# A change to a kernel

A Trainium2 kernel in raw Bass. Each change is traced through the code before it is run; then its result is given, and at the end why.

## The inputs

From the reference program:

~~~python
kernel_name = 'mk_vit_tower_d1_tok_img768_r4_97742f'
~~~

The reference program's inputs, by name, type and shape:

~~~text
x: float32 [64, 4, 137, 137]
L0_tok_W: float32 [192, 676]
L0_tok_b: float32 [192]
L0_tok_pos_emb: float32 [121, 192]
L0_attn_Wq: float32 [192, 192]
L0_attn_Wk: float32 [192, 192]
L0_attn_bk: float32 [192]
L0_attn_Wv: float32 [192, 192]
L0_attn_bv: float32 [192]
L0_attn_gq: float32 [192]
L0_attn_gk: float32 [192]
L0_attn_Wo: float32 [192, 192]
L0_attn_bo: float32 [192]
L0_ffn_Wr: float32 [8, 192]
L0_ffn_W1: float32 [8, 768, 192]
L0_ffn_b1: float32 [8, 768]
L0_ffn_W2: float32 [8, 192, 768]
L0_ffn_b2: float32 [8, 192]
L0_ffn_sW1: float32 [768, 192]
L0_ffn_sb1: float32 [768]
L0_ffn_sW2: float32 [192, 768]
L0_ffn_sb2: float32 [192]
~~~

## The kernel

This version passes the check below. Parts that the changes do not touch are left out, as marked.

~~~python
from contextlib import ExitStack
import concourse.bass as bass
from concourse import mybir
F32 = mybir.dt.float32
F32R = mybir.dt.float32r
U32 = mybir.dt.uint32
ALU = mybir.AluOpType
ACT = mybir.ActivationFunctionType
AX = mybir.AxisListType.X
P = 128
B = 64
N = 121
T = B * N
D = 192
DH = D // 2
NH = 12
HD = 16
NG = NH // 4
NE = 8
H = 768
MH = H // P
KE = 6
EPS = 1e-5
# ... lines 24 to 38 left out
C_TRI = C_ID + P
# ... lines 40 to 45 left out
class Image:
    def __init__(self, q, off, least=None):
        self.q, self.off = q, off
        self.fixed = least is None
        self.least = 4 * (q if self.fixed else least) + off
        self.n = 4 * q + off
        self.m4, self.m2, self.pair = off % 4, off % 2, (off // 2) % 2
        self.quad = q + off // 4
        self.half = 2 * q + off // 2
    def valid(self):
        return not self.fixed or 0 <= self.n < B
    def since(self, k):
        assert self.fixed or self.least >= k
        return self.least >= k
class Slot:
    def __init__(self, q, off, least=None):
        self.fixed = least is None
        self.least = 2 * (q if self.fixed else least) + off
        self.n = 2 * q + off
        self.par = off % 2
        self.half = q + off // 2
        self.routed = self.least < NSLOT
        self.k = self.n - NSLOT
        self.khalf = self.half - NSLOT // 2
        self.wn = self.n if self.routed else NSLOT
        self.wpar = self.par if self.routed else 0
        self.whalf = self.half if self.routed else NSLOT // 2
        self.rows = P if self.routed else SE
        self.cols = GROUPS * self.rows
    def valid(self):
        return not self.fixed or 0 <= self.n < NALL
    def weights(self):
        return self.least <= NSLOT
    def since(self, k):
        assert self.fixed or self.least >= k or not self.routed or k > NSLOT
        return self.least >= k
    def tokens(self, rows):
        return rows[bass.ds(self.k * (SR * GROUPS), SR * GROUPS), :].rearrange("(p g) d -> p g d", g=GROUPS)
def build(nc, a):
    ctx = ExitStack()
    with ctx:
        def sb(name, shape, dt=F32, c=ctx):
            return c.enter_context(nc.sbuf_tensor(name, shape, dt))
# ... lines 89 to 94 stand in the diff
        h2_rows = nc.dram_tensor("h2_rows", [T, D], F32, kind="Internal").ap()
        meta_rows = nc.dram_tensor("meta_rows", [T, 4], F32, kind="Internal").ap()
        consts = sb("consts", [P, C_END])
        ident = consts[:, C_ID:C_ID + P]
        tri = consts[0:N, C_TRI:C_TRI + N]
        identr = sb("identr", [P, P], F32R)
        ones = sb("ones", [P, P])
        cmask = sb("cmask", [N, 2, 2, NE])
# ... lines 103 to 114 left out
        cnt = sb("cnt", [P, NE])
# ... lines 116 to 124 left out
        we = sb("we", [P, KE, D], F32, one)
        wqkv = sb("wqkv", [DH + 1, 2, 3 * D], F32, one)
        wo = sb("wo", [DH + 1, 2, D], F32, one)
        wr = sb("wr", [DH, 2, NE], F32, one)
        gains = sb("gains", [P, 2, NG], F32, one)
        gain = sb("gain", [P, NG], F32, one)
        posb = sb("posb", [N, 2, D], F32, one)
        mhalf = sb("mhalf", [N, 2], F32, one)
        xin = sb("xin", [P, 2, KE, N], F32, one)
        h = sb("h", [N, 2, D], F32, one)
        xln = sb("xln", [N, 2, D], F32, one)
        hx = sb("hx", [N, 4, D], F32, one)
# ... lines 137 to 140 left out
        stq = sb("stq", [N, 2, 2, 6], F32, one)
        mvq = sb("mvq", [N, 2, 2, 2], F32, one)
        veq = sb("veq", [N, 2, 2], F32, one)
        rsq = sb("rsq", [N, 2, 2], F32, one)
        st2 = sb("st2", [N, 2, 6], F32, one)
        mv2 = sb("mv2", [N, 2, 2], F32, one)
        ve2 = sb("ve2", [N, 2, 1], F32, one)
        rs2 = sb("rs2", [N, 2, 1], F32, one)
        xlnT = sb("xlnT", [DH + 1, 2, 2, N], F32, one)
        qpad = sb("qpad", [N, 2, NH, 32], F32, one)
        kpad = sb("kpad", [N, 2, NH, 32], F32, one)
        qT = sb("qT", [P, 2, NG, N], F32, one)
        kT = sb("kT", [P, 2, NG, N], F32, one)
        vsb = sb("vsb", [N, 2, D], F32, one)
        vn = sb("vn", [N, 2, D], F32, one)
        negmax = sb("negmax", [N, 2, NH], F32, one)
        rowsum = sb("rowsum", [N, 2, NH], F32, one)
        rinv = sb("rinv", [N, 2, NH], F32, one)
        probs = sb("probs", [N, 2, NH, N], F32, one)
        osb = sb("osb", [N, 2, D], F32, one)
        oT = sb("oT", [DH + 1, 2, 2, N], F32, one)
        h2 = sb("h2", [N, 2, D], F32, one)
        xf = sb("xf", [N, 4, D], F32, one)
        xfT = sb("xfT", [DH, 2, 2, N], F32, one)
        lg = sb("lg", [N, 2, 2, NE], F32, one)
# ... lines 166 to 168 left out
        mask = sb("mask", [N, 2, 2, NE], F32, one)
        place = sb("place", [N, 2, 2, NE], F32, one)
# ... lines 171 to 189 left out
        st_h2 = [sem(f"st_h2{i}") for i in range(2)]
        st_xf = [sem(f"st_xf{i}") for i in range(4)]
        st_meta = [sem(f"st_meta{i}") for i in range(2)]
        scat = [sem(f"scat{i}") for i in range(4)]
        ps_emb, ps_q, ps_k, ps_av, ps_qk, ps_v, ps_sc, ps_oT, ps_xfT, ps_xlnT, ps_wo, ps_lg, ps_pre = (
            sem(n) for n in ("ps_emb", "ps_q", "ps_k", "ps_av", "ps_qk", "ps_v", "ps_sc", "ps_oT", "ps_xfT",
                             "ps_xlnT", "ps_wo", "ps_lg", "ps_pre"))
        sb_q, sb_k, sb_o, sb_v, sb_oT, sb_xfT, sb_xlnT, exps = (
            sem(n) for n in ("sb_q", "sb_k", "sb_o", "sb_v", "sb_oT", "sb_xfT", "sb_xlnT", "exps"))
        d_ln1, d_qk, d_max, d_v, d_ln2, d_lg, d_route = (
            sem(n) for n in ("d_ln1", "d_qk", "d_max", "d_v", "d_ln2", "d_lg", "d_route"))
        p_rs1, p_rsq, p_rs2, p_hx = (sem(n) for n in ("p_rs1", "p_rsq", "p_rs2", "p_hx"))
        dve_passed, pool_passed = sem("dve_passed"), sem("pool_passed")
        init_v, init_p = sem("init_v"), sem("init_p")
        ps_cnt, d_tab, st_zero = sem("ps_cnt"), sem("d_tab"), sem("st_zero")
# ... lines 205 to 211 left out
        LN1, QKN, LN2, ROUTE = 5, 7, 5, 15
        def phase1_over(eng):
# ... lines 214 to 216 left out
            for i in range(2):
                eng.wait_ge(st_h2[i], 16 * B // 2)
                eng.wait_ge(st_meta[i], 16 * B // 4)
            eng.wait_ge(exps, NH * B)
            eng.wait_ge(sb_xfT, B)
            eng.wait_ge(ps_cnt, 1)
            eng.wait_ge(d_route, ROUTE * B // 2)
            eng.wait_ge(p_rs2, B)
# ... lines 225 to 238 left out
        def phase2_sp(sp):
            sp.wait_ge(d_tab, TAB)
            sp.wait_ge(init_p, 7)
            for i in range(4):
                sp.wait_ge(scat[i], 32 * B // 4)
# ... lines 244 to 248 left out
            for i in range(4):
                sp.wait_ge(st_xf[i], 16 * B // 4)
            for i in range(2):
                sp.wait_ge(st_h2[i], 16 * B // 2)
                sp.wait_ge(st_meta[i], 16 * B // 4)
# ... lines 254 to 258 left out
            def step(at):
# ... lines 260 to 298 left out
                elif s.valid():
# ... lines 300 to 307 left out
                        .then_inc(ld_b2[s.par], 16)
                if s.valid() and not s.routed:
                    if s.since(NSLOT + 2):
                        sp.wait_ge(d_out, 2 * (s.k - 2) + 2)
                    sp.dma_start(acc[:, s.par], s.tokens(h2_rows)).then_inc(ld_h2[s.par], 16)
            slots(sp, step)
            for i in range(2):
# ... lines 315 to 321 stand in the diff
                s = at(1)
                if s.valid():
                    pe.wait_ge(sb_T, 3 * s.n + 3)
                    pe.wait_ge(w1_hi, 3 * s.wn + 3)
                    pe.wait_ge(w1_lo, 2 * s.wn + 2)
                    for m in range(MH):
                        if m >= 3:
                            pe.wait_ge(sb_h, MH * s.n + m - 2)
                        elif s.since(1):
                            pe.wait_ge(sb_h, MH * (s.n - 1) + m + 4)
                        for n, (wt, c) in enumerate(((w1h, 2), (w1h, 1), (w1h, 0), (w1l, 1), (w1l, 0))):
                            mm = pe.matmul(banks[m % 3][:, 0:s.cols], wt[:, s.wpar, c * H + m * P:c * H + (m + 1) * P],
                                           xT[:, s.par, c, 0:s.cols], start=n == 0, stop=n == 4)
                        mm.then_inc(ps_h, 1)
                s = at(2)
                if s.valid():
                    pe.wait_ge(d_xs, 2 * s.n + 2)
                    for c in range(3):
                        if s.since(1):
                            pe.wait_ge(sb_T, 3 * (s.n - 1) + c + 1)
                        for g in range(GROUPS):
                            mm = pe.transpose(banks[5 + c][:, g * s.rows:(g + 1) * s.rows].bitcast(F32R),
                                              xsplit[0:s.rows, g, c * P:(c + 1) * P], identr[0:s.rows, 0:s.rows])
                        mm.then_inc(ps_T, 1)
                s = at(0)
                if s.valid():
# ... lines 348 to 350 left out
                    for g in range(GROUPS):
# ... lines 352 to 354 left out
                        for ht, wt in ((hl, w2h), (hh, w2l), (hh, w2h)):
                            for k in range(MH):
                                mm = pe.matmul(banks[3 + g // 2][0:s.rows, (g % 2) * D:(g % 2 + 1) * D],
# ... lines 358 to 360 left out
                        if g % 2:
                            mm.then_inc(ps_y, 1)
            slots(pe, step)
        def phase2_act(act):
            phase1_over(act)
            def step(at):
# ... lines 367 to 376 left out
                def w2_high(n):
                    s = at(1)
                    if s.valid() and s.weights():
# ... lines 380 to 384 left out
                        half = W2C // 2
                        act.activation(w2h[:, s.par, n * half:(n + 1) * half], w2raw[:, n * half:(n + 1) * half],
                                       ACT.Copy).then_inc(w2_hi, 1)
                def relu(m):
                    s = at(1)
                    if s.valid():
# ... lines 391 to 397 left out
                        act.activation(hf[:, m % 2, 0:s.cols], banks[m % 3][:, 0:s.cols], ACT.Relu,
                                       bias=b1[:, s.wpar, m:m + 1]).then_inc(sb_h, 1)
# ... lines 400 to 406 left out
                if s.valid():
                    for c in range(3):
# ... lines 409 to 411 left out
                        act.activation(xT[:, s.par, c, 0:s.cols], banks[5 + c][:, 0:s.cols], ACT.Copy).then_inc(sb_T, 1)
                if s.valid() and not s.routed:
                    act.wait_ge(d_idx, 5 * s.k + 5)
                    act.activation(gate[:, s.par, 1], gate[:, s.par, 0], ACT.Exp).then_inc(a_gate, 1)
            slots(act, step)
        def phase2_pool(pool):
            phase1_over(pool)
            def step(at):
                def low(s, done, high, highs, raw, hi, lo, cols):
                    for i in range(2):
                        cut = slice(i * cols, (i + 1) * cols)
                        pool.wait_ge(high, highs * s.n + (highs if i else 1))
                        pool.tensor_tensor(lo[:, s.par, cut], raw[:, cut], hi[:, s.par, cut].bitcast(F32),
                                           ALU.subtract).then_inc(done, 1)
# ... lines 426 to 436 left out
                if s.valid() and not s.routed:
# ... lines 438 to 443 left out
                    pool.sem_inc(pool_passed, 1)
# ... lines 445 to 450 left out
            slots(pool, step)
        def phase2_dve(dve):
            dve.tensor_copy(identr[:], ident).then_inc(init_v, 1)
            done = [0]
            def chain(ins):
                ins.then_inc(d_tab, 1)
                done[0] += 1
# ... lines 458 to 464 stand in the diff
            chain(dve.tensor_reduce(nsl[:], tcmp[:], AX, ALU.add))
            chain(dve.tensor_tensor(tcum[:], consts[0:1, C_LE:C_END].rearrange("p (e f) -> p e f", e=NE),
                                    nsl[0:1].unsqueeze(1).broadcast_to([1, NE, NE]), ALU.mult))
            chain(dve.tensor_reduce(cum[:], tcum[:], AX, ALU.add))
            chain(dve.tensor_scalar(step8[:], nsl[:], -float(TS), float(CAP), ALU.mult, ALU.add))
            chain(dve.tensor_tensor(past[:], slot_no.unsqueeze(2).broadcast_to([1, NSLOT, NE]),
                                    cum[:].unsqueeze(1).broadcast_to([1, NSLOT, NE]), ALU.is_ge))
            chain(dve.tensor_tensor(tmul[:], past[:], step8[0:1].unsqueeze(1).broadcast_to([1, NSLOT, NE]), ALU.mult))
            chain(dve.tensor_reduce(tsum[:, 0], tmul[:, :, 0:NE - 1], AX, ALU.add))
            chain(dve.scalar_tensor_tensor(out=tsum[:, 1], in0=slot_no, scalar=float(TS), in1=tsum[:, 0],
                                           op0=ALU.mult, op1=ALU.add))
            chain(dve.tensor_scalar(tsum[:, 2], past[:, :, NE - 1], -1.0, 1.0, ALU.mult, ALU.add))
            chain(dve.tensor_tensor(tsum[:, 3], tsum[:, 1], tsum[:, 2], ALU.mult))
            chain(dve.tensor_reduce(tsum[:, 4], past[:, :, 0:NE - 1], AX, ALU.add))
            chain(dve.tensor_copy(table[:, 0], tsum[:, 3]))
            chain(dve.tensor_copy(table[:, 1], tsum[:, 4]))
            assert done[0] == TAB
            phase1_over(dve)
            def step(at):
                def split_h(m):
                    s = at(1)
                    if s.valid():
# ... lines 487 to 492 left out
                        dve.tensor_tensor(hl[:, s.par, m, 0:s.cols], hf[:, m % 2, 0:s.cols],
                                          hh[:, s.par, m, 0:s.cols].bitcast(F32), ALU.subtract).then_inc(d_h, 1)
# ... lines 495 to 497 left out
                if s.valid():
                    dve.wait_ge(ld_xr[s.par], 16 * s.half + 16)
# ... lines 500 to 503 left out
                    dve.tensor_tensor(xsplit[:, :, D:2 * D], xr[:, s.par], xsplit[:, :, 0:D].bitcast(F32),
                                      ALU.subtract).then_inc(d_xs, 1)
# ... lines 506 to 508 left out
                if s.valid() and not s.routed:
                    base = 3 * s.k
                    dve.wait_ge(a_gate, s.k + 1)
                    dve.tensor_scalar(gate[:, s.par, 2], gate[:, s.par, 1], 1.0, None, ALU.add).then_inc(d_gate, 1)
# ... lines 513 to 518 left out
                if s.valid() and not s.routed:
# ... lines 520 to 523 left out
                    for k in range(2):
                        for g in range(GROUPS):
                            if k:
                                dve.wait_ge(d_acc, base + g + 1)
                            dve.scalar_tensor_tensor(out=acc[:, s.par, g], in0=ye[:, s.par, k, g],
                                                     scalar=gate[:, s.par, 3 + k, g:g + 1], in1=acc[:, s.par, g],
                                                     op0=ALU.mult, op1=ALU.add).then_inc(d_acc, 1)
                s = at(2)
                if s.valid() and not s.routed:
# ... lines 533 to 539 left out
                    dve.tensor_tensor(behind[:], behind[:],
                                      step8[0:SR, 0:regions].unsqueeze(1).unsqueeze(1).broadcast_to(shape),
                                      ALU.mult).then_inc(d_idx, 1)
                    dve.wait_ge(d_idx, base + 2)
                    dve.tensor_reduce(moved[:], behind[:], AX, ALU.add).then_inc(d_idx, 1)
                    dve.wait_ge(d_idx, base + 3)
                    dve.tensor_tensor(gidx[:, s.par], mrow[:, s.par, :, 2:4], moved[:], ALU.subtract).then_inc(d_idx, 1)
                    dve.tensor_tensor(gate[:, s.par, 0], mrow[:, s.par, :, 1], mrow[:, s.par, :, 0],
                                      ALU.subtract).then_inc(d_idx, 1)
                s = at(0)
                if s.valid():
                    dve.wait_ge(ld_b2[s.wpar], 16 * s.whalf + 16)
                    if s.since(2):
                        dve.wait_ge(st_y[s.par], 16 * s.half)
                    r = P if s.routed else SR
                    for j in range(2):
                        dve.wait_ge(ps_y, 2 * s.n + j + 1)
                        dve.tensor_tensor(ysb[0:r, s.par, 2 * j:2 * j + 2],
                                          banks[3 + j][0:r, 0:2 * D].rearrange("p (g d) -> p g d", g=2),
                                          b2[0:r, s.wpar].unsqueeze(1).broadcast_to([r, 2, D]), ALU.add)\
                            .then_inc(d_y, 1)
                if s.valid() and not s.routed:
                    dve.wait_ge(d_acc, 8 * s.k + 8)
                    for j in range(2):
                        dve.wait_ge(d_y, 2 * s.n + j + 1)
                        y = ysb[0:SR, s.par, 2 * j:2 * j + 2]
                        dve.scalar_tensor_tensor(out=y, in0=y, scalar=MOE_SCALE, in1=acc[:, s.par, 2 * j:2 * j + 2],
                                                 op0=ALU.mult, op1=ALU.add).then_inc(d_out, 1)
# ... lines 568 to 582 left out
        def _(sp):
            for to, of in ((we, a["we"]), (wqkv, a["wqkv"]), (wo, a["wo"]), (wr, a["wr"]), (gains, a["gains"]),
                           (posb, a["posb"]), (consts, a["consts"])):
                sp.dma_start(to[:], of).then_inc(ld_w, 16)
            def step(at, u):
                b = at(4)
                if b.valid():
                    if b.since(2):
# ... lines 591 to 597 stand in the diff
                    sp.wait_ge(d_ln2, LN2 * b.n + LN2)
                    sp.dma_start(xf_rows[bass.ds(b.n * N, N), :], xf[:, b.m4]).then_inc(st_xf[b.m4], 16)
                b = at(-4)
                if b.valid() and u % 2 == 0:
                    sp.wait_ge(d_route, ROUTE * b.half + ROUTE)
                    sp.dma_start(meta_rows[bass.ds(b.n * N, 2 * N), :].rearrange("(j p) c -> p j c", j=2),
                                 meta[:, b.pair]).then_inc(st_meta[b.pair], 16)
# ... lines 605 to 607 left out
        def _(pe):
            def transposes(out, of, width, n):
                for t in range(n):
                    last = pe.transpose(out[0:width, t * N:(t + 1) * N], of[:, t * width:(t + 1) * width],
                                        ident[0:N, 0:N])
                return last
            pe.wait_ge(ld_w, 16 * NW1)
            pe.wait_ge(init_v, 1)
            pe.wait_ge(init_p, 7)
            def step(at, u):
# ... lines 618 to 670 stand in the diff
                    pe.wait_ge(sb_k, b.n + 1)
                    for r in range(4):
# ... lines 673 to 718 stand in the diff
        def _(act):
            def copy(out, ps):
                return act.activation(out, ps, ACT.Copy)
# ... lines 722 to 784 stand in the diff
        def _(pool):
            pool.memset(ones[:], 1.0).then_inc(init_p, 1)
            pool.memset(qpad[:], 0.0).then_inc(init_p, 1)
            pool.memset(kpad[:], 0.0).then_inc(init_p, 1)
            pool.wait_ge(init_p, 3)
            pool.memset(xlnT[DH:DH + 1], 1.0).then_inc(init_p, 1)
            pool.wait_ge(init_p, 4)
            pool.memset(oT[DH:DH + 1], 1.0).then_inc(init_p, 1)
            pool.wait_ge(init_p, 5)
            pool.memset(mhalf[:], -0.5).then_inc(init_p, 1)
# ... lines 795 to 800 stand in the diff
                    if b.since(2):
                        pool.wait_ge(d_ln1, LN1 * (b.n - 2) + 5)
                    pool.tensor_tensor(rs1[:, b.m2], ve1[:, b.m2], mhalf[:, 0:1], ALU.pow).then_inc(p_rs1, 1)
                b = at(1)
                if b.valid():
                    pool.wait_ge(d_qk, QKN * b.n + 5)
                    pool.tensor_tensor(rsq[:, b.m2], veq[:, b.m2], mhalf[:], ALU.pow).then_inc(p_rsq, 1)
                b = at(2)
                if b.valid():
                    pool.wait_ge(d_ln1, LN1 * b.n + LN1)
                    if b.since(4):
                        pool.wait_ge(d_ln2, LN2 * (b.n - 4) + 1)
                    pool.tensor_tensor(hx[:, b.m4], h[:, b.m2], xln[:, b.m2], ALU.add).then_inc(p_hx, 1)
                b = at(-4)
                if b.valid():
                    pool.wait_ge(d_route, ROUTE * b.half + ROUTE)
                    pool.sem_inc(pool_passed, 1)
                    for k in range(2):
                        pool.indirect_dma_start(
# ... lines 820 to 829 stand in the diff
        def _(dve):
            dve.wait_ge(ld_w, 16 * NW1)
            dve.scalar_tensor_tensor(out=gain[:], in0=gains[:, 0], scalar=HSCALE, in1=gains[:, 1],
                                     op0=ALU.mult, op1=ALU.mult).then_inc(init_v, 1)
            dve.tensor_tensor(posb[:, 0], posb[:, 0], posb[:, 1], ALU.add).then_inc(init_v, 1)
            dve.memset(cmask[:, 0, 0], 0.0).then_inc(init_v, 1)
            dve.wait_ge(init_v, 3)
            dve.wait_ge(init_p, 7)
            def norm_stats(b, src, s, mv, ve, done, base):
                dve.bn_stats(s, src).then_inc(done, 1)
                dve.wait_ge(done, base + 1)
                dve.sem_inc(dve_passed, 1)
                dve.bn_aggr(mv, s).then_inc(done, 1)
                dve.wait_ge(done, base + 2)
                dve.tensor_scalar(ve, mv[:, 1:2], EPS, None, ALU.add).then_inc(done, 1)
            def step(at, u):
                def maxima(r):
                    b = at(0)
                    if not b.valid():
                        return
                    dve.wait_ge(ps_sc, 4 * b.n + r + 1)
# ... lines 851 to 857 stand in the diff
                    dve.wait_ge(exps, NH * b.n + NH)
                    dve.reciprocal(rinv[:, b.m2], rowsum[:, b.m2]).then_inc(d_v, 1)
                    dve.wait_ge(d_v, 2 * b.n + 1)
                    dve.wait_ge(sb_v, b.n + 1)
                    if b.since(2):
                        dve.wait_ge(ps_av, b.n - 1)
# ... lines 864 to 891 stand in the diff
                    dve.wait_ge(p_rs1, b.n + 1)
                    if b.since(2):
# ... lines 894 to 904 stand in the diff
                    for j in range(2):
                        dve.tensor_tensor(picked[:, pp, j], hot[:, pp, j],
                                          place[:, pp, j].unsqueeze(1).broadcast_to([N, 2, NE]), ALU.mult)\
                            .then_inc(d_route, 1)
                    dve.wait_ge(d_route, base + 13)
                    if b.since(4):
                        dve.wait_ge(st_meta[pp], 16 * (b.quad))
                        dve.wait_ge(scat[b.m4], 32 * (b.quad))
                        dve.wait_ge(scat[b.m4 + 1], 32 * (b.quad))
                    dve.tensor_reduce(meta[:, pp, :, 2:4], picked[:, pp], AX, ALU.add).then_inc(d_route, 1)
                    dve.wait_ge(d_route, base + 14)
# ... lines 916 to 946 stand in the diff
                    dve.sem_inc(dve_passed, 1)
                    for j in range(2):
                        dve.max(top[:, pp, j], lg[:, pp, j]).then_inc(d_route, 1)
                    dve.wait_ge(d_route, base + 2)
                    dve.sem_inc(dve_passed, 1)
                    for j in range(2):
                        dve.max_index(topi[:, pp, j], top[:, pp, j], lg[:, pp, j]).then_inc(d_route, 1)
                    if b.since(5):
                        dve.wait_ge(st_meta[pp], 16 * (b.quad))
                    dve.tensor_copy(meta[:, pp, :, 0:2], top[:, pp, :, 0:2]).then_inc(d_route, 1)
                    dve.wait_ge(d_route, base + 4)
                    for j in range(2):
                        dve.tensor_tensor(hot[:, pp, j],
                                          consts[0:N, C_IOTA:C_IOTA + NE].unsqueeze(1).broadcast_to([N, 2, NE]),
                                          topi[:, pp, j, 0:2].unsqueeze(2).broadcast_to([N, 2, NE]),
                                          ALU.is_equal).then_inc(d_route, 1)
                    dve.wait_ge(d_route, base + 7)
                    dve.tensor_tensor(mask[:, pp], hot[:, pp, :, 0], hot[:, pp, :, 1], ALU.add).then_inc(d_route, 1)
                    dve.wait_ge(d_route, base + 8)
                    dve.tensor_tensor(cmask[:, pp, 1], cmask[:, pp, 0], mask[:, pp, 0], ALU.add).then_inc(d_route, 1)
# ... lines 967 to 981 stand in the diff
    import numpy as np
    import concourse.bacc as bacc
    from concourse.bass_utils import run_bass_kernel_spmd
    def f(name):
        return np.asarray(inputs[name])
    x = np.pad(f("x"), ((0, 0), (0, 0), (3, 3), (3, 3))).reshape(B, 4, 11, 13, 11, 13)
    x = x.transpose(0, 1, 3, 5, 2, 4).reshape(B, 676, N)
    x = np.pad(x, ((0, 0), (0, KE * P - 676), (0, 0))).reshape(B, KE, P, N).transpose(0, 2, 1, 3)
    we = np.pad(f("L0_tok_W").T, ((0, KE * P - 676), (0, 0))).reshape(KE, P, D).transpose(1, 0, 2)
    def with_bias(weight, bias):
        t = np.zeros((DH + 1, 2, weight.shape[0]), weight.dtype)
        t[0:DH] = weight.T.reshape(2, DH, -1).transpose(1, 0, 2)
        t[DH, 1] = bias
        return t
    wqkv = np.concatenate([with_bias(f("L0_attn_Wq"), np.zeros(D, np.float32)),
                           with_bias(f("L0_attn_Wk"), f("L0_attn_bk")),
                           with_bias(f("L0_attn_Wv"), f("L0_attn_bv"))], axis=2)
    wr = f("L0_ffn_Wr").T.reshape(2, DH, NE).transpose(1, 0, 2)
    gains = np.zeros((P, 2, NG), np.float32)
    for j, name in enumerate(("L0_attn_gq", "L0_attn_gk")):
        gains.reshape(4, 32, 2, NG)[:, 0:HD, j] = f(name).reshape(NG, 4, HD).transpose(1, 2, 0)
    posb = np.stack([f("L0_tok_pos_emb"), np.broadcast_to(f("L0_tok_b"), (N, D))], axis=1)
# ... lines 1004 to 1012 left out
    consts[:, C_TRI:C_TRI + P] = np.triu(np.ones((P, P)), 1)
# ... lines 1014 to 1028 left out
~~~

## The check

Each version is built for the chip and then run in the instruction-level simulator with its race detector on. The run must end, and the outputs must be finite and agree with the reference within bounds. A version can fail by a data race, a semaphore race, a deadlock, NaN or inf, wrong values, a read of memory that it has not written, or a refusal by the build. The simulator fills memory that was never written with NaN and refuses most reads of bytes that still belong to an earlier tile. The race detector takes semaphore waits and drains, with what follows from them, as order. Queue order serves between TensorE's matmuls and transposes, except in the row-tile case below; on another engine it does not order a compute instruction's write after an earlier compute instruction's read, whatever the distance. It also counts as data races, when nothing orders them, two engines on one PSUM bank and 32-partition quadrant, reads included; two matmuls from different row tiles of one tiling mode into one bank and quadrant; and two Pool instructions in which different Q7 cores both read or both write the same 16 partitions, the cores being counted from each operand's start partition. A wait on an engine's compute instruction covers its earlier compute instructions. Most reads of SBUF or PSUM bytes last written under another tensor's name are refused, padding included.

## Change 1, to the kernel above

~~~diff
--- before.py
+++ after.py
@@ -89,6 +89,10 @@
         def sem(name):
             return ctx.enter_context(nc.semaphore(name))
         banks = [ctx.enter_context(nc.psum_tensor(f"bank{i}", [P, 512], F32)) for i in range(8)]
+        wo_ps, emb_ps = banks[6][0:N, 0:D], banks[6][0:N, D:2 * D]
+        lg_ps, pre_ps = banks[6][0:N, 2 * D:2 * D + NE], banks[6][0:N, 2 * D + NE:2 * D + 3 * NE]
+        v_ps, o_ps = banks[7][0:N, 0:D], banks[7][0:N, D:2 * D]
+        cnt_ps = banks[7][:, 2 * D:2 * D + NE]
         xs_rows = nc.dram_tensor("xs_rows", [NE * CAP, D], F32, kind="Internal").ap()
         y_rows = nc.dram_tensor("y_rows", [NSLOT * TS, D], F32, kind="Internal").ap()
         xf_rows = nc.dram_tensor("xf_rows", [T, D], F32, kind="Internal").ap()
@@ -315,7 +319,7 @@
                 sp.wait_ge(st_y[i], 16 * NALL // 2)
         def phase2_pe(pe):
             pe.wait_ge(d_route, ROUTE * B // 2)
-            pe.matmul(banks[1][:, 320:320 + NE], ones[0:N, :], cmask[:, 0, 0], start=True, stop=True).then_inc(ps_cnt, 1)
+            pe.matmul(cnt_ps, ones[0:N, :], cmask[:, 0, 0], start=True, stop=True).then_inc(ps_cnt, 1)
             phase1_over(pe)
             pe.wait_ge(init_v, 4)
             def step(at):
@@ -458,7 +462,7 @@
                 dve.wait_ge(d_tab, done[0])
             slot_no = consts[0:1, C_SLOT:C_SLOT + NSLOT]
             dve.wait_ge(ps_cnt, 1)
-            chain(dve.tensor_copy(cnt[:], banks[1][:, 320:320 + NE]))
+            chain(dve.tensor_copy(cnt[:], cnt_ps))
             chain(dve.tensor_tensor(zrow[:], cnt[0:1, :], consts[0:1, C_CAP:C_CAP + NE], ALU.add))
             chain(dve.tensor_tensor(tcmp[:], cnt[:].unsqueeze(2).broadcast_to([P, NE, NTHR]),
                                     consts[:, C_THR:C_THR + NTHR].unsqueeze(1).broadcast_to([P, NE, NTHR]), ALU.is_gt))
@@ -591,7 +595,7 @@
                         sp.wait_ge(ps_emb, b.n - 1)
                     sp.dma_start(xin[:, b.m2], a["x"][bass.ds(b.n, 1)].rearrange("o p k n -> p (o k) n"))\
                         .then_inc(ld_x[b.m2], 16)
-                b = at(-1)
+                b = at(-2)
                 if b.valid():
                     sp.wait_ge(d_ln2, LN2 * b.n + 1)
                     sp.dma_start(h2_rows[bass.ds(b.n * N, N), :], h2[:, b.m2]).then_inc(st_h2[b.m2], 16)
@@ -618,53 +622,29 @@
                 b = at(0)
                 if b.valid():
                     pe.wait_ge(d_qk, QKN * b.n + QKN)
-                    transposes(banks[2], qpad[:, b.m2].rearrange("p h c -> p (h c)"), P, NG).then_inc(ps_q, 1)
-                    pe.wait_ge(sb_v, b.n + 1)
-                    transposes(banks[3], kpad[:, b.m2].rearrange("p h c -> p (h c)"), P, NG).then_inc(ps_k, 1)
+                    transposes(banks[4], qpad[:, b.m2].rearrange("p h c -> p (h c)"), P, NG).then_inc(ps_q, 1)
+                    pe.wait_ge(sb_xlnT, min(b.n + 2, B) if b.fixed else b.n + 2)
+                    if b.since(2):
+                        pe.wait_ge(sb_oT, b.n - 1)
+                    transposes(banks[5], kpad[:, b.m2].rearrange("p h c -> p (h c)"), P, NG).then_inc(ps_k, 1)
+                b = at(-2)
+                if b.valid():
+                    pe.wait_ge(sb_oT, b.n + 1)
+                    if b.since(1):
+                        pe.wait_ge(sb_xfT, b.n)
+                    for t in range(2):
+                        mm = pe.matmul(wo_ps, oT[:, b.m2, t, :], wo[:, t, :], start=t == 0, stop=t == 1)
+                    mm.then_inc(ps_wo, 1)
                 b = at(2)
                 if b.valid():
-                    if b.since(4):
-                        pe.wait_ge(d_ln2, LN2 * (b.n - 4) + 1)
-                    elif b.since(1):
-                        pe.wait_ge(sb_xlnT, b.n)
+                    if b.since(1):
+                        pe.wait_ge(d_ln1, LN1 * (b.n - 1) + 1)
+                    if b.since(5):
+                        pe.wait_ge(sb_xfT, b.n - 4)
                     pe.wait_ge(ld_x[b.m2], 16 * b.half + 16)
                     for k in range(KE):
-                        mm = pe.matmul(banks[0][0:N, 0:D], xin[:, b.m2, k, :], we[:, k, :], start=k == 0, stop=k == KE - 1)
+                        mm = pe.matmul(emb_ps, xin[:, b.m2, k, :], we[:, k, :], start=k == 0, stop=k == KE - 1)
                     mm.then_inc(ps_emb, 1)
-                b = at(-4)
-                if b.valid() and u % 2 == 0:
-                    pe.wait_ge(d_route, ROUTE * b.half + 10)
-                    out = banks[1][0:N, 304:304 + 2 * NE]
-                    pe.matmul(out, ones[0:N, 0:N], cmask[:, b.pair].rearrange("p j e -> p (j e)"), start=True, stop=False)
-                    pe.matmul(out, tri, mask[:, b.pair].rearrange("p j e -> p (j e)"), start=False, stop=True)\
-                        .then_inc(ps_pre, 1)
-                b = at(-1)
-                if b.valid():
-                    pe.wait_ge(d_v, 2 * b.n + 2)
-                    pe.wait_ge(exps, NH * b.n + NH)
-                    if at(0).valid():
-                        pe.wait_ge(sb_k, b.n + 2)
-                    for hd in range(NH):
-                        mm = pe.matmul(banks[3][0:N, hd * HD:(hd + 1) * HD], probs[:, b.m2, hd, :],
-                                       vn[:, b.m2, hd * HD:(hd + 1) * HD], start=True, stop=True)
-                    mm.then_inc(ps_av, 1)
-                b = at(1)
-                if b.valid():
-                    pe.wait_ge(sb_xlnT, b.n + 1)
-                    if b.since(1):
-                        pe.wait_ge(sb_q, NG * b.n)
-                    for t in range(2):
-                        mm = pe.matmul(banks[2][0:N, 0:2 * D], xlnT[:, b.m2, t, :], wqkv[:, t, 0:2 * D],
-                                       start=t == 0, stop=t == 1)
-                    mm.then_inc(ps_qk, 1)
-                    if b.since(2):
-                        pe.wait_ge(sb_o, b.n - 1)
-                    elif b.since(1):
-                        pe.wait_ge(sb_k, b.n)
-                    for t in range(2):
-                        mm = pe.matmul(banks[3][0:N, 0:D], xlnT[:, b.m2, t, :], wqkv[:, t, 2 * D:3 * D],
-                                       start=t == 0, stop=t == 1)
-                    mm.then_inc(ps_v, 1)
                 b = at(0)
                 if b.valid():
                     pe.wait_ge(sb_q, NG * b.n + NG)
@@ -673,46 +653,62 @@
                         if b.since(1):
                             pe.wait_ge(exps, NH * (b.n - 1) + NG * (r + 1))
                         for t in range(NG):
-                            mm = pe.matmul(banks[4 + r][0:N, t * N:(t + 1) * N], kT[32 * r:32 * r + HD, b.m2, t, :],
+                            mm = pe.matmul(banks[r][0:N, t * N:(t + 1) * N], kT[32 * r:32 * r + HD, b.m2, t, :],
                                            qT[32 * r:32 * r + HD, b.m2, t, :], start=True, stop=True)
                         mm.then_inc(ps_sc, 1)
+                b = at(-4)
+                if b.valid() and u % 2 == 0:
+                    pe.wait_ge(d_route, ROUTE * b.half + 10)
+                    pe.matmul(pre_ps, ones[0:N, 0:N], cmask[:, b.pair].rearrange("p j e -> p (j e)"), start=True, stop=False)
+                    pe.matmul(pre_ps, tri, mask[:, b.pair].rearrange("p j e -> p (j e)"), start=False, stop=True)\
+                        .then_inc(ps_pre, 1)
+                b = at(1)
+                if b.valid():
+                    pe.wait_ge(sb_xlnT, b.n + 1)
+                    if b.since(1):
+                        pe.wait_ge(sb_q, NG * b.n)
+                    for t in range(2):
+                        mm = pe.matmul(banks[4][0:N, 0:2 * D], xlnT[:, b.m2, t, :], wqkv[:, t, 0:2 * D],
+                                       start=t == 0, stop=t == 1)
+                    mm.then_inc(ps_qk, 1)
+                    if b.since(1):
+                        pe.wait_ge(sb_v, b.n)
+                    for t in range(2):
+                        mm = pe.matmul(v_ps, xlnT[:, b.m2, t, :], wqkv[:, t, 2 * D:3 * D],
+                                       start=t == 0, stop=t == 1)
+                    mm.then_inc(ps_v, 1)
+                b = at(2)
+                if b.valid():
+                    pe.wait_ge(d_ln1, LN1 * b.n + LN1)
+                    transposes(banks[5][:, 2 * N:], xln[:, b.m2], DH, 2).then_inc(ps_xlnT, 1)
+                b = at(-2)
+                if b.valid():
+                    pe.wait_ge(d_ln2, LN2 * b.n + LN2)
+                    if at(2).valid():
+                        pe.wait_ge(d_ln1, LN1 * at(2).n + 1)
+                    transposes(banks[6], xf[:, b.m4], DH, 2).then_inc(ps_xfT, 1)
                 b = at(-1)
                 if b.valid():
+                    pe.wait_ge(d_v, 2 * b.n + 2)
+                    pe.wait_ge(exps, NH * b.n + NH)
+                    if b.since(1):
+                        pe.wait_ge(sb_o, b.n)
+                    for hd in range(NH):
+                        mm = pe.matmul(o_ps[:, hd * HD:(hd + 1) * HD], probs[:, b.m2, hd, :],
+                                       vn[:, b.m2, hd * HD:(hd + 1) * HD], start=True, stop=True)
+                    mm.then_inc(ps_av, 1)
+                b = at(-2)
+                if b.valid():
+                    pe.wait_ge(sb_xfT, b.n + 1)
+                    if b.since(1):
+                        pe.wait_ge(d_lg, b.n)
+                    for t in range(2):
+                        mm = pe.matmul(lg_ps, xfT[:, b.m2, t, :], wr[:, t, :], start=t == 0, stop=t == 1)
+                    mm.then_inc(ps_lg, 1)
+                b = at(-1)
+                if b.valid():
                     pe.wait_ge(sb_o, b.n + 1)
-                    if b.since(2):
-                        pe.wait_ge(d_lg, b.n - 1)
-                    if u % 2 == 0 and b.since(3):
-                        pe.wait_ge(d_route, ROUTE * at(-4).half + 11)
-                    transposes(banks[1], osb[:, b.m2], DH, 2).then_inc(ps_oT, 1)
-                b = at(-2)
-                if b.valid():
-                    pe.wait_ge(d_ln2, LN2 * b.n + LN2)
-                    if at(-1).valid():
-                        pe.wait_ge(sb_oT, b.n + 2)
-                    elif at(-1).n == B:
-                        pe.wait_ge(d_lg, b.n)
-                    transposes(banks[1], xf[:, b.m4], DH, 2).then_inc(ps_xfT, 1)
-                b = at(2)
-                if b.valid():
-                    pe.wait_ge(d_ln1, LN1 * b.n + LN1)
-                    transposes(banks[0], xln[:, b.m2], DH, 2).then_inc(ps_xlnT, 1)
-                b = at(-1)
-                if b.valid():
-                    pe.wait_ge(sb_oT, b.n + 1)
-                    if at(2).valid():
-                        pe.wait_ge(sb_xlnT, b.n + 4)
-                    else:
-                        pe.wait_ge(d_ln2, LN2 * (b.n - 1) + 1)
-                    for t in range(2):
-                        mm = pe.matmul(banks[0][0:N, 0:D], oT[:, b.m2, t, :], wo[:, t, :], start=t == 0, stop=t == 1)
-                    mm.then_inc(ps_wo, 1)
-                b = at(-2)
-                if b.valid():
-                    pe.wait_ge(sb_xfT, b.n + 1)
-                    for t in range(2):
-                        mm = pe.matmul(banks[1][0:N, 256:256 + NE], xfT[:, b.m2, t, :], wr[:, t, :],
-                                       start=t == 0, stop=t == 1)
-                    mm.then_inc(ps_lg, 1)
+                    transposes(banks[5], osb[:, b.m2], DH, 2).then_inc(ps_oT, 1)
             quads(pe, step)
             phase2_pe(pe)
         @block.scalar
@@ -722,63 +718,54 @@
             act.wait_ge(init_v, 1)
             act.wait_ge(init_p, 7)
             def step(at, u):
-                def exp(r):
-                    b = at(0)
-                    if not b.valid():
-                        return
-                    act.wait_ge(d_max, 4 * b.n + r + 1)
-                    if r == 0 and b.since(2):
-                        act.wait_ge(ps_av, b.n - 1)
-                        act.wait_ge(d_v, 2 * (b.n - 2) + 1)
-                    for t in range(NG):
-                        hd = 4 * t + r
-                        act.activation(probs[:, b.m2, hd, :], banks[4 + r][0:N, t * N:(t + 1) * N], ACT.Exp,
-                                       bias=negmax[:, b.m2, hd:hd + 1], accum_out=rowsum[:, b.m2, hd:hd + 1])\
-                            .then_inc(exps, 1)
                 b = at(0)
                 if b.valid():
                     act.wait_ge(ps_q, b.n + 1)
                     if b.since(2):
                         act.wait_ge(ps_sc, 4 * (b.n - 2) + 4)
                     for t in range(NG):
-                        act.activation(qT[:, b.m2, t, :], banks[2][:, t * N:(t + 1) * N], ACT.Copy,
+                        act.activation(qT[:, b.m2, t, :], banks[4][:, t * N:(t + 1) * N], ACT.Copy,
                                        scale=gain[:, t:t + 1]).then_inc(sb_q, 1)
                     act.wait_ge(ps_k, b.n + 1)
-                    copy(kT[:, b.m2].rearrange("p t n -> p (t n)"), banks[3][:, 0:NG * N]).then_inc(sb_k, 1)
+                    copy(kT[:, b.m2].rearrange("p t n -> p (t n)"), banks[5][:, 0:NG * N]).then_inc(sb_k, 1)
+                    for r in range(4):
+                        act.wait_ge(d_max, 4 * b.n + r + 1)
+                        if r == 0 and b.since(2):
+                            act.wait_ge(ps_av, b.n - 1)
+                            act.wait_ge(d_v, 2 * (b.n - 2) + 1)
+                        for t in range(NG):
+                            hd = 4 * t + r
+                            act.activation(probs[:, b.m2, hd, :], banks[r][0:N, t * N:(t + 1) * N], ACT.Exp,
+                                           bias=negmax[:, b.m2, hd:hd + 1], accum_out=rowsum[:, b.m2, hd:hd + 1])\
+                                .then_inc(exps, 1)
+                b = at(1)
+                if b.valid():
+                    act.wait_ge(ps_v, b.n + 1)
+                    if b.since(2):
+                        act.wait_ge(d_v, 2 * (b.n - 2) + 2)
+                    copy(vsb[:, b.m2], v_ps).then_inc(sb_v, 1)
+                b = at(2)
+                if b.valid():
+                    act.wait_ge(ps_xlnT, b.n + 1)
+                    if b.since(2):
+                        act.wait_ge(ps_v, b.n - 1)
+                    copy(xlnT[0:DH, b.m2].rearrange("p t n -> p (t n)"), banks[5][0:DH, 2 * N:4 * N]).then_inc(sb_xlnT, 1)
+                b = at(-2)
+                if b.valid():
+                    act.wait_ge(ps_xfT, b.n + 1)
+                    if b.since(2):
+                        act.wait_ge(ps_lg, b.n - 1)
+                    copy(xfT[:, b.m2].rearrange("p t n -> p (t n)"), banks[6][0:DH, 0:2 * N]).then_inc(sb_xfT, 1)
                 b = at(-1)
                 if b.valid():
                     act.wait_ge(ps_av, b.n + 1)
                     if b.since(2):
                         act.wait_ge(ps_oT, b.n - 1)
-                    copy(osb[:, b.m2], banks[3][0:N, 0:D]).then_inc(sb_o, 1)
-                b = at(1)
-                if b.valid():
-                    act.wait_ge(ps_v, b.n + 1)
-                    if b.since(2):
-                        act.wait_ge(d_v, 2 * (b.n - 2) + 2)
-                    copy(vsb[:, b.m2], banks[3][0:N, 0:D]).then_inc(sb_v, 1)
-                exp(0)
-                exp(1)
-                b = at(-1)
-                if b.valid():
+                    copy(osb[:, b.m2], o_ps).then_inc(sb_o, 1)
                     act.wait_ge(ps_oT, b.n + 1)
                     if b.since(2):
                         act.wait_ge(ps_wo, b.n - 1)
-                    copy(oT[0:DH, b.m2].rearrange("p t n -> p (t n)"), banks[1][0:DH, 0:2 * N]).then_inc(sb_oT, 1)
-                exp(2)
-                b = at(-2)
-                if b.valid():
-                    act.wait_ge(ps_xfT, b.n + 1)
-                    if b.since(2):
-                        act.wait_ge(ps_lg, b.n - 1)
-                    copy(xfT[:, b.m2].rearrange("p t n -> p (t n)"), banks[1][0:DH, 0:2 * N]).then_inc(sb_xfT, 1)
-                b = at(2)
-                if b.valid():
-                    act.wait_ge(ps_xlnT, b.n + 1)
-                    if b.since(2):
-                        act.wait_ge(ps_v, b.n - 1)
-                    copy(xlnT[0:DH, b.m2].rearrange("p t n -> p (t n)"), banks[0][0:DH, 0:2 * N]).then_inc(sb_xlnT, 1)
-                exp(3)
+                    copy(oT[0:DH, b.m2].rearrange("p t n -> p (t n)"), banks[5][0:DH, 0:2 * N]).then_inc(sb_oT, 1)
             quads(act, step)
             phase2_act(act)
         @block.gpsimd
@@ -795,6 +782,10 @@
             pool.memset(ztile[:], 0.0).then_inc(init_p, 1)
             pool.wait_ge(init_p, 7)
             def step(at, u):
+                b = at(-2)
+                if b.valid():
+                    pool.wait_ge(d_ln2, LN2 * b.n + 4)
+                    pool.tensor_tensor(rs2[:, b.m2], ve2[:, b.m2], mhalf[:, 0:1], ALU.pow).then_inc(p_rs2, 1)
                 b = at(2)
                 if b.valid():
                     pool.wait_ge(d_ln1, LN1 * b.n + 4)
@@ -820,10 +811,6 @@
                             out=xs_rows,
                             out_offset=bass.IndirectOffsetOnAxis(ap=dest[:, b.pair, b.m2, k:k + 1], axis=0),
                             in_=xf[:, b.m4], in_offset=None).then_inc(scat[b.m4], 16)
-                b = at(-1)
-                if b.valid():
-                    pool.wait_ge(d_ln2, LN2 * b.n + 4)
-                    pool.tensor_tensor(rs2[:, b.m2], ve2[:, b.m2], mhalf[:, 0:1], ALU.pow).then_inc(p_rs2, 1)
             quads(pool, step)
             phase2_pool(pool)
         @block.vector
@@ -851,7 +838,7 @@
                     if r == 0 and b.since(2):
                         dve.wait_ge(exps, NH * (b.n - 2) + NH)
                     dve.tensor_reduce(negmax[:, b.m2, r:NH:4],
-                                      banks[4 + r][0:N, 0:NG * N].rearrange("p (t n) -> p t n", t=NG),
+                                      banks[r][0:N, 0:NG * N].rearrange("p (t n) -> p t n", t=NG),
                                       AX, ALU.max, negate=True).then_inc(d_max, 1)
                 b = at(-1)
                 if b.valid():
@@ -864,28 +851,35 @@
                     dve.tensor_tensor(vn[:, b.m2].rearrange("p (h c) -> p h c", h=NH),
                                       vsb[:, b.m2].rearrange("p (h c) -> p h c", h=NH),
                                       rinv[:, b.m2].unsqueeze(2).broadcast_to([N, NH, HD]), ALU.mult).then_inc(d_v, 1)
+                b = at(-2)
+                if b.valid():
+                    dve.wait_ge(ps_wo, b.n + 1)
+                    dve.wait_ge(p_hx, b.n + 1)
+                    if b.since(2):
+                        dve.wait_ge(st_h2[b.m2], 16 * b.half)
+                    dve.tensor_tensor(h2[:, b.m2], wo_ps, hx[:, b.m4], ALU.add).then_inc(d_ln2, 1)
+                    dve.wait_ge(d_ln2, LN2 * b.n + 1)
+                    if b.since(2):
+                        dve.wait_ge(p_rs2, b.n - 1)
+                    norm_stats(b, h2[:, b.m2], st2[:, b.m2], mv2[:, b.m2], ve2[:, b.m2], d_ln2, LN2 * b.n + 1)
                 b = at(2)
                 if b.valid():
                     dve.wait_ge(ps_emb, b.n + 1)
                     if b.since(2):
                         dve.wait_ge(p_hx, b.n - 1)
-                    dve.tensor_tensor(h[:, b.m2], banks[0][0:N, 0:D], posb[:, 0], ALU.add).then_inc(d_ln1, 1)
+                    dve.tensor_tensor(h[:, b.m2], emb_ps, posb[:, 0], ALU.add).then_inc(d_ln1, 1)
                     dve.wait_ge(d_ln1, LN1 * b.n + 1)
                     norm_stats(b, h[:, b.m2], st1[:, b.m2], mv1[:, b.m2], ve1[:, b.m2], d_ln1, LN1 * b.n + 1)
-                b = at(1)
-                if b.valid():
-                    dve.wait_ge(ps_qk, b.n + 1)
-                    for j in range(2):
-                        dve.bn_stats(stq[:, b.m2, j], banks[2][0:N, j * D:(j + 1) * D]).then_inc(d_qk, 1)
-                    dve.wait_ge(d_qk, QKN * b.n + 2)
-                    dve.sem_inc(dve_passed, 1)
-                    for j in range(2):
-                        dve.bn_aggr(mvq[:, b.m2, j], stq[:, b.m2, j]).then_inc(d_qk, 1)
-                    dve.wait_ge(d_qk, QKN * b.n + 4)
-                    if b.since(2):
-                        dve.wait_ge(p_rsq, b.n - 1)
-                    dve.tensor_scalar(veq[:, b.m2], mvq[:, b.m2, :, 1], EPS, None, ALU.add).then_inc(d_qk, 1)
                 maxima(0)
+                b = at(-2)
+                if b.valid():
+                    dve.wait_ge(p_rs2, b.n + 1)
+                    if b.since(4):
+                        dve.wait_ge(st_xf[b.m4], 16 * b.quad)
+                        dve.wait_ge(scat[b.m4], 32 * b.quad)
+                        dve.wait_ge(ps_xfT, b.n - 3)
+                    dve.tensor_scalar(xf[:, b.m4], h2[:, b.m2], mv2[:, b.m2, 0:1], rs2[:, b.m2],
+                                      ALU.subtract, ALU.mult).then_inc(d_ln2, 1)
                 maxima(1)
                 b = at(2)
                 if b.valid():
@@ -894,11 +888,13 @@
                         dve.wait_ge(ps_xlnT, b.n - 1)
                     dve.tensor_scalar(xln[:, b.m2], h[:, b.m2], mv1[:, b.m2, 0:1], rs1[:, b.m2],
                                       ALU.subtract, ALU.mult).then_inc(d_ln1, 1)
+                maxima(2)
+                maxima(3)
                 b = at(-4)
                 if b.valid() and u % 2 == 0:
                     pp, base = b.pair, ROUTE * b.half
                     dve.wait_ge(ps_pre, b.half + 1)
-                    dve.tensor_tensor(place[:, pp], banks[1][0:N, 304:304 + 2 * NE].rearrange("p (j e) -> p j e", j=2),
+                    dve.tensor_tensor(place[:, pp], pre_ps.rearrange("p (j e) -> p j e", j=2),
                                       consts[0:N, C_CAP:C_CAP + NE].unsqueeze(1).broadcast_to([N, 2, NE]),
                                       ALU.add).then_inc(d_route, 1)
                     dve.wait_ge(d_route, base + 11)
@@ -916,31 +912,31 @@
                     dve.tensor_copy(dest[:, pp], meta[:, pp, :, 2:4]).then_inc(d_route, 1)
                 b = at(1)
                 if b.valid():
+                    dve.wait_ge(ps_qk, b.n + 1)
+                    for j in range(2):
+                        dve.bn_stats(stq[:, b.m2, j], banks[4][0:N, j * D:(j + 1) * D]).then_inc(d_qk, 1)
+                    dve.wait_ge(d_qk, QKN * b.n + 2)
+                    dve.sem_inc(dve_passed, 1)
+                    for j in range(2):
+                        dve.bn_aggr(mvq[:, b.m2, j], stq[:, b.m2, j]).then_inc(d_qk, 1)
+                    dve.wait_ge(d_qk, QKN * b.n + 4)
+                    if b.since(2):
+                        dve.wait_ge(p_rsq, b.n - 1)
+                    dve.tensor_scalar(veq[:, b.m2], mvq[:, b.m2, :, 1], EPS, None, ALU.add).then_inc(d_qk, 1)
+                b = at(1)
+                if b.valid():
                     dve.wait_ge(p_rsq, b.n + 1)
                     if b.since(2):
                         dve.wait_ge(ps_k, b.n - 1)
                     for j, pad in enumerate((qpad, kpad)):
                         dve.tensor_scalar(pad[:, b.m2, :, 0:HD],
-                                          banks[2][0:N, j * D:(j + 1) * D].rearrange("p (h c) -> p h c", h=NH),
+                                          banks[4][0:N, j * D:(j + 1) * D].rearrange("p (h c) -> p h c", h=NH),
                                           mvq[:, b.m2, j, 0:1], rsq[:, b.m2, j:j + 1],
                                           ALU.subtract, ALU.mult).then_inc(d_qk, 1)
-                maxima(2)
-                maxima(3)
-                b = at(-1)
-                if b.valid():
-                    dve.wait_ge(ps_wo, b.n + 1)
-                    dve.wait_ge(p_hx, b.n + 1)
-                    if b.since(2):
-                        dve.wait_ge(st_h2[b.m2], 16 * b.half)
-                    dve.tensor_tensor(h2[:, b.m2], banks[0][0:N, 0:D], hx[:, b.m4], ALU.add).then_inc(d_ln2, 1)
-                    dve.wait_ge(d_ln2, LN2 * b.n + 1)
-                    if b.since(2):
-                        dve.wait_ge(p_rs2, b.n - 1)
-                    norm_stats(b, h2[:, b.m2], st2[:, b.m2], mv2[:, b.m2], ve2[:, b.m2], d_ln2, LN2 * b.n + 1)
                 b = at(-2)
                 if b.valid():
                     dve.wait_ge(ps_lg, b.n + 1)
-                    dve.tensor_copy(lg[:, b.pair, b.m2], banks[1][0:N, 256:256 + NE]).then_inc(d_lg, 1)
+                    dve.tensor_copy(lg[:, b.pair, b.m2], lg_ps).then_inc(d_lg, 1)
                 if b.valid() and u % 2 == 1:
                     pp, base = b.pair, ROUTE * b.half
                     dve.wait_ge(d_lg, b.n + 1)
@@ -967,15 +963,6 @@
                     dve.wait_ge(d_route, base + 9)
                     dve.tensor_tensor(cmask[:, 1 - pp, 0], cmask[:, pp, 1], mask[:, pp, 1], ALU.add)\
                         .then_inc(d_route, 1)
-                b = at(-1)
-                if b.valid():
-                    dve.wait_ge(p_rs2, b.n + 1)
-                    if b.since(4):
-                        dve.wait_ge(st_xf[b.m4], 16 * b.quad)
-                        dve.wait_ge(scat[b.m4], 32 * b.quad)
-                        dve.wait_ge(ps_xfT, b.n - 3)
-                    dve.tensor_scalar(xf[:, b.m4], h2[:, b.m2], mv2[:, b.m2, 0:1], rs2[:, b.m2],
-                                      ALU.subtract, ALU.mult).then_inc(d_ln2, 1)
             quads(dve, step)
             phase2_dve(dve)
 def kernel(**inputs):
~~~

### Trace

1. Hunks in order.
- New views. Bank 6 holds `wo_ps` (columns 0:192), `emb_ps` (192:384), `lg_ps` (384:392) and `pre_ps` (392:408). Bank 7 holds `v_ps` (0:192), `o_ps` (192:384) and `cnt_ps` (384:392).
- Phase 2 PE and DVE: the count moves from bank 1 to `cnt_ps`.
- SP: the h2/xf store moves from `at(-1)` to `at(-2)`.
- PE: scores go to banks 0-3, q transposes and qk to bank 4. The k, xlnT (columns 242:484) and oT (0:242) transposes go to bank 5, and xfT goes to bank 6 columns 0:242. The order and waits are rewritten; wo moves to `at(-2)`.
- ACT: the order is rewritten, with the same copies from the new banks.
- Pool: rs2 moves to `at(-2)`, first in the step.
- DVE: maxima read banks 0-3, h2 and xf move to `at(-2)`, qk stats move later, and lg/place/h read bank 6.

2. Sizes and operands. `[P,512]` F32 is one 2 KiB bank. Bank 6 ends at column 408, bank 7 at 392, bank 5 at 4*121 = 484. All fit. Matmuls and transposes write PSUM, ACT and DVE read it, and Pool touches only SBUF (`ve2`, `mhalf`, `rs2`). Nothing here is illegal for its engine.

3. Do clears of written bits break a group? The Trainium skill's PSUM page says `first_mm` clears the bits of the whole bank in the written quadrants. In bank 6 the groups wo (2 matmuls), emb (6), pre (2) and lg (2) are each issued start to stop with no other matmul between. No open group loses its bits, and finished data stay in place. Values are safe on that ground.

4. Bank 4, image i in step i. q transposes wait `d_qk, QKN * b.n + QKN`, after DVE's last read of the qk result for image i. The qk matmul for i+1 waits `sb_q, NG * b.n` with b.n = i+1, which is 3(i+1), after all three qT copies for i. Next, `bn_stats` waits `ps_qk`. Bank 4 is ordered.

5. Bank 5. k transposes wait `sb_xlnT` i+2 (image i+1, copied in step i-1) and `sb_oT` i-1 (image i-2, also step i-1). At i=0 the first wait needs 2, for images 0 and 1 produced in steps -2 and -1, so it can be met. At i=63 `min(65, 64)` gives 64, the final total. xlnT transposes come after `sb_k, b.n + 1` in the scores block, so the k transposes in bank 5 have been read. oT transposes wait `sb_o, b.n + 1`; in ACT's order the osb copy comes after the xlnT copy, and a wait covers the engine's earlier instructions. Bank 5 is ordered in the steady state.

6. Bank 6, first pair: wo, then emb. Step i=2, PE: `at(-2)` is image 0. It waits `sb_oT` 1, runs two matmuls into `wo_ps` and increments `ps_wo` to 1. PE's next block is `at(2)`, image 4. Its waits are `d_ln1, LN1 * (b.n - 1) + 1` = 16, and `ld_x[0]` at 16*2+16 = 48; `since(5)` is false for image 4. Then six matmuls write `emb_ps`, bank 6, partitions 0:121.
DVE in step 2: `dve.wait_ge(ps_wo, b.n + 1)`, `p_hx` 1, then `dve.tensor_tensor(h2[:, b.m2], wo_ps, hx[:, b.m4], ALU.add).then_inc(d_ln2, 1)`, reading bank 6, partitions 0:121.
Does any emb wait cover that read? `d_ln1` 16 is image 3's h add, made in DVE step 1, before the step-2 h2 add. `ld_x` is a load completion: SP issues it for image 4 after `ps_emb` for image 2, so it carries nothing about `d_ln2` of image 0. The xin load does not follow the h2 read.

7. Could the opposite order hold, with DVE's h2 read after the emb matmuls? It waits only `ps_wo` (which fires before emb), `p_hx`, and for later images `st_h2`. `ps_emb` of image 4 is awaited only in the following DVE block. So neither direction is ordered.

8. Middle trip, i=10. wo is image 8, and emb is image 12, which waits `d_ln1` 5*11+1 = 56 (DVE step 9) and `sb_xfT, b.n - 4` = 8, image 7's xfT copy by ACT in step 9. That copy follows xf of image 7, not h2 of image 8. The first `d_ln2` wait of PE in the step is at the xfT transposes, well after emb. The overlap therefore remains in every steady step. At the last trips `at(2)` is invalid and this particular pair vanishes, but it has already occurred.

9. Are disjoint columns enough? wo uses 0:192 and emb uses 192:384. The Trainium skill's PSUM page measures a collision for two engines on one bank and quadrant even at disjoint columns. The check counts it too. TensorE queue order does not help, since one side is DVE.

10. Second pair in bank 6: the lg read. In step i-1 DVE's `dve.tensor_copy(lg[:, b.pair, b.m2], lg_ps)` comes after the qk normalisation. PE's wo in step i has passed `d_qk` for image i, `sb_xlnT`, `sb_oT` i-1 and `sb_xfT` i-2. None follows the lg read of image i-3. `d_lg, b.n` is awaited only before the later lg matmul. The removed `pe.wait_ge(d_lg, b.n - 1)` used to guard such a reuse. This pair is unordered as well.

11. Third pair: pre after emb. `pre_ps` waits only `d_route` base+10, from the previous step, while DVE's h add of `emb_ps` may be running. The scores waits between need `sb_q`, `sb_k` and `exps` of image i-1, which do not follow DVE's step-i h add. Unordered.

12. Bank 7. PE's v matmul for i+1 is followed by o matmuls for i-1, waiting `d_v`, `exps` of i-1 and `sb_o, b.n`. ACT's `copy(vsb[:, b.m2], v_ps)` for i+1 in the same step is not covered by any of them. xfT waits only DVE counts. This is another TensorE write against a ScalarE read of one bank.

13. Can a deadlock come first? Step 2: PE's wo needs `sb_oT` 1 from ACT step 1, which needs `ps_oT` from PE step 1; that is present. DVE's xf needs `p_rs2`, which Pool issues first in its step after `d_ln2` +4, from DVE's norm_stats. PE scores then feed maxima(0). ACT reaches v after all exps, and its exps need maxima(3), which needs scores and xf, with no need of v. No cycle shows in the first trips.

14. Weighing: values look right and the waits can be met, but bank 6 is shared by a PE write and a DVE read with no semaphore between. The pair in step 6 is met first, at step i=2, and DVE's read starts on the same increment after which PE goes on to emb, so it should be near certain. Steps 10 to 12 add further pairs. The forecast is a PSUM bank conflict reported as a data race.

Verdict before the run: it fails with a data race (chance of passing: 4 in 100).

### Result

The version failed with a data race.

~~~text
PsumBankConflict: PSUM bank conflict (core 0): Activation READ(bank7) and the earlier PE WRITE(bank7) both use PSUM bank 7, partitions 0-31, and nothing orders them: the earlier instruction is PE instruction #92 and engine Activation is only synchronized with PE instructions through #78.
Prior Instruction I-1406 :  PE Matmult out=[dt.float32@bank7_set+368:[[512, 121], [1, 16]]] in=[dt.float32@vn_set+176:[[384, 121], [1, 16]], dt.float32@probs_set+1331:[[2904, 121], [1, 121]]] start_tensor_calc=True stop_tensor_calc=True tile_size=(128, 128) tile_position=(0, 0)  update:S[ps_av]++1
Current Instruction I-5054 : ACT Activation wait:S[d_v]>=2 out=[dt.float32@vsb_set:[[384, 121], [1, 192]]] in=[dt.float32@bank7_set:[[512, 121], [1, 192]], 0, 1, 0] func=ActivationFunctionType.Copy  update:S[sb_v]++1
~~~

## Trying a fix

Step 12 found it. `d_v>=2` makes I-5054 the `vsb` copy of image 2; I-1406 is the last `o_ps` matmul of image 0, both in step 1 on bank 7. `sb_v` must gate `o_ps`. Steps 6, 10 and 11, plus `place` before `xfT`, need waits too.

~~~diff
--- before.py
+++ after.py
@@ -633,4 +633,5 @@
                     if b.since(1):
                         pe.wait_ge(sb_xfT, b.n)
+                        pe.wait_ge(d_lg, b.n)
                     for t in range(2):
                         mm = pe.matmul(wo_ps, oT[:, b.m2, t, :], wo[:, t, :], start=t == 0, stop=t == 1)
@@ -642,4 +643,6 @@
                     if b.since(5):
                         pe.wait_ge(sb_xfT, b.n - 4)
+                    if b.since(4):
+                        pe.wait_ge(d_ln2, LN2 * (b.n - 4) + 1)
                     pe.wait_ge(ld_x[b.m2], 16 * b.half + 16)
                     for k in range(KE):
@@ -660,4 +663,8 @@
                 if b.valid() and u % 2 == 0:
                     pe.wait_ge(d_route, ROUTE * b.half + 10)
+                    if at(2).valid():
+                        pe.wait_ge(d_ln1, LN1 * at(2).n + 1)
+                    elif at(-2).valid():
+                        pe.wait_ge(d_ln2, LN2 * at(-2).n + 1)
                     pe.matmul(pre_ps, ones[0:N, 0:N], cmask[:, b.pair].rearrange("p j e -> p (j e)"), start=True, stop=False)
                     pe.matmul(pre_ps, tri, mask[:, b.pair].rearrange("p j e -> p (j e)"), start=False, stop=True)\
@@ -687,4 +694,6 @@
                     if at(2).valid():
                         pe.wait_ge(d_ln1, LN1 * at(2).n + 1)
+                    if u % 2 == 0 and at(-4).valid():
+                        pe.wait_ge(d_route, ROUTE * at(-4).half + 11)
                     transposes(banks[6], xf[:, b.m4], DH, 2).then_inc(ps_xfT, 1)
                 b = at(-1)
@@ -694,4 +703,6 @@
                     if b.since(1):
                         pe.wait_ge(sb_o, b.n)
+                    if at(1).valid():
+                        pe.wait_ge(sb_v, b.n + 3)
                     for hd in range(NH):
                         mm = pe.matmul(o_ps[:, hd * HD:(hd + 1) * HD], probs[:, b.m2, hd, :],
~~~

Each TensorE write to banks 6 and 7 now follows the last ScalarE or VectorE read there, including the last trips, where `emb_ps` has gone. The added waits could close a cycle, but every awaited read stands before anything that needs the held matmul. The `since(4)` assertion is weaker than the existing `since(5)`. Banks 4 and 5 recount as ordered; left-out lines and an unseen buffer hazard remain the main risk. Chance of passing: 88 in 100.

The patched version passed the check.

The pass bears out `sb_v` as the missing order for the reported pair; it proves none of the bank 6 hunks singly, and the patched version was not run on a chip. The patch cures the fault and keeps the packing. It gives up overlap: `o_ps` matmuls now wait until ACT has finished the current image's exps and the `vsb` copy, and `emb_ps` waits for the h2 add. The later `d_lg, b.n` before `lg_ps` is now redundant.

## Why change 1 failed

The deciding rule is in the message and on the Trainium skill's PSUM page: two engines on one bank and quadrant collide, even at disjoint columns. The passing kernel also shared bank 3, but V waited `sb_o` for the previous output copy, and the K transposes between V and the next output matmuls waited `sb_v`. A chip would be harmed when the accesses overlap, with error 1004 and wrong reads; not run.

The trace in hindsight. The forecast was right. Step 12 holds the reported pair; step 9 supplies the rule.

Step 14 is false: "The pair in step 6 is met first, at step i=2". The run stopped earlier, at step 1, in bank 7.

The result settles step 12 only. The bank 6 pairs of steps 6, 10 and 11 follow from the printed waits but were not reported. The trace passes over a further pair, which also follows from them: on even steps the xfT transposes waited for nothing that follows DVE's `place` read of `pre_ps`. The patched version has waits for all of these, and passed.

To carry over. When PSUM regions are packed into one bank, check that any two accesses by different engines to the same bank and 32-partition quadrant are ordered one way or the other, whatever their columns and reads included. Check the first and last trips as well, where guards drop waits.
